# A change to a kernel

A Trainium2 kernel in Tile for eight cores. Each change is traced through the code before it is run; then its result is given, and at the end why.

## The inputs

From the reference program:

~~~python
kernel_name = 'mk_xattn_ffn_d1_seqx_r4_1e1269'
~~~

The reference program's inputs, by name, type and shape, before any split over the cores:

~~~text
x: bfloat16 [4, 512, 512]
ctx_512: bfloat16 [4, 512, 128]
L0_xattn_W0: bfloat16 [8, 128, 64]
L0_xattn_a_self0: bfloat16 [8, 64]
L0_xattn_a_neigh0: bfloat16 [8, 64]
L0_xattn_b0: bfloat16 [8, 64]
L0_xattn_W1: bfloat16 [8, 512, 64]
L0_xattn_a_self1: bfloat16 [8, 64]
L0_xattn_a_neigh1: bfloat16 [8, 64]
L0_xattn_b1: bfloat16 [8, 64]
L0_ffn_gate_up_proj: bfloat16 [4, 512, 1024]
L0_ffn_down_proj: bfloat16 [4, 512, 512]
~~~

## The kernel

This version passes the check below. Lines that stand in the diff are not repeated here, as marked.

~~~python
from concourse import bass, mybir
from concourse.libnrt import (
    TRN2_NUM_CORES_PER_NODE,
    PhysicalAddress,
    get_dma_mask_from_physical,
    logical_to_physical_core_id,
)
from concourse.masks import make_identity
BF = mybir.dt.bfloat16
F32 = mybir.dt.float32
ALU = mybir.AluOpType
ACTF = mybir.ActivationFunctionType
ENG = mybir.EngineType
H = 8
O = 64
MASKV = -10000000000.0
def input_shard_spec():
    pair = ("core_a", "core_b")
    return {"x": (pair, "hbm", None), "ctx_512": (pair, None, None)}
def _route(arm, dst_rank):
    logical = arm.logical
    target = logical - logical % 8 + dst_rank
    phys = logical_to_physical_core_id(target, arm.node_id_4, trn_type="TRN2")
    mask = get_dma_mask_from_physical(arm.pa.phys, phys)
    return PhysicalAddress.from_phys(phys), mask
def kernel(tc, ins, outs):
    nc = tc.nc
    PE, ACT, DVE, POOL, SP = nc.tensor, nc.scalar, nc.vector, nc.gpsimd, nc.sync
    ins = {k: v[tuple(slice(None) for _ in v.shape)] for k, v in ins.items()}
    x, ctx, out = ins["x"], ins["ctx_512"], outs[0]
    out = out[tuple(slice(None) for _ in out.shape)]
    with (
        tc.sbuf_pool(name="const", bufs=1) as cp,
        tc.sbuf_pool(name="work", bufs=2) as wp,
        tc.psum_pool(name="big", bufs=2) as pb,
        tc.psum_pool(name="tp", bufs=2) as pt,
        tc.psum_pool(name="acc", bufs=2) as pa,
    ):
        hT = cp.tile([128, 2, 4, 128], BF, name="hT")
# ... lines 40 to 64 stand in the diff
            for k in range(2):
                SP.dma_start(xm[0:64, :, k, :], xv[0][:, :, bass.ds((own, oth)[k], 256)])
                ACT.dma_start(xm[64:128, :, k, :], xv[1][:, :, bass.ds((owna, otha)[k], 256)])
            brow = cp.tile([128, 2, 512], BF, name="brow")
            DVE.memset(brow[:], 0.0)
            for l in range(2):
                SP.dma_start(
                    brow[0:1, l, :], ins["L0_xattn_b%d" % l].rearrange("h o -> (h o)").unsqueeze(0)
                )
            W1 = cp.tile([128, 4, H, O], BF, name="W1")
            for kc in range(4):
                SP.dma_start(
                    W1[:, kc],
# ... lines 78 to 85 stand in the diff
                SP.dma_start(
                    Wgu[:, e], ins["L0_ffn_gate_up_proj"][e].rearrange("(k p) d -> p k d", p=128)
                )
                SP.dma_start(
                    Wd[:, e], ins["L0_ffn_down_proj"][e].rearrange("(k p) d -> p k d", p=128)
                )
            wa0 = cp.tile([128, 128], BF, name="wa0")
            POOL.memset(wa0[:], 0.0)
            pm = cp.tile([128, 4], F32, name="pm")
# ... lines 95 to 103 stand in the diff
                for c in range(4):
# ... lines 105 to 115 stand in the diff
            aT = cp.tile([128, 32], BF, name="aT")
            DVE.tensor_copy(aT[:], aT_ps[:])
            A = [cp.tile([128, 4, 16], BF, name="A%d" % l) for l in range(2)]
            for l in range(2):
                DVE.tensor_tensor(
                    A[l][:],
                    amask[:].rearrange("p c s h -> p c (s h)"),
# ... lines 123 to 274 stand in the diff
                for arm in tc.SwitchCoreId([ENG.Pool], n=4 * TRN2_NUM_CORES_PER_NODE):
                    r = arm.logical % 8
                    to, mask = _route(arm, r ^ 1)
                    cc.remote_dma(
                        hTm[:, b], hT[:, b], remote_sem=cc.sems[b],
# ... lines 280 to 315 stand in the diff
                    xn[:], x2[:, b, :], mv2[:, 0:1], rstd2[:], op0=ALU.subtract, op1=ALU.mult
                )
# ... lines 318 to 367 stand in the diff
    return get_dma_mask_from_physical(src, arm.pa.phys)
~~~

## The check

Each version is built for the chip and then run in the instruction-level simulator with its race detector on. The run must end, and the outputs must be finite and agree with the reference within bounds. A version can fail by a data race, a semaphore race, a deadlock, NaN or inf, wrong values, a read of memory that it has not written, or a refusal by the build. The simulator fills memory that was never written with NaN and refuses most reads of bytes that still belong to an earlier tile. Tile gives a tile its slot at its first write; tiles of one tag take their slots in the order in which the code first writes them, while other ready work may be reordered; a deadlock over slots is found when the kernel is built.

## Change 1, to the kernel above

~~~diff
--- before.py
+++ after.py
@@ -40,25 +40,27 @@
         hTm = cp.tile([128, 2, 4, 128], BF, name="hTm")
         gath = cp.tile([128, 8, 2, 512], BF, name="gath")
         with tc.collective(
-            replica_groups=[list(range(8))], shared_outs=[hTm[:], gath[:]], sems=4
-        ) as cc:
+            replica_groups=[list(range(8))], shared_outs=[hTm[:], gath[:]], sems=5
+        ) as cc, tc.manual_schedule(engines={ENG.PE, ENG.Activation, ENG.DVE}):
             ident = cp.tile([128, 128], BF, name="ident")
             make_identity(nc, ident[:])
             hf = SP.snap(SP.partition_id() % 2)
             own, oth = hf * 256, 256 - hf * 256
             hfa = ACT.snap(ACT.partition_id() % 2)
             owna, otha = hfa * 256, 256 - hfa * 256
+            a_nat = cp.tile([32, 2, O], BF, name="a_nat")
+            W0 = cp.tile([128, H, O], BF, name="W0")
+            ACT.dma_start(W0[:], ins["L0_xattn_W0"].rearrange("h f o -> f h o"))
+            for k, nm in enumerate(("a_self0", "a_neigh0")):
+                ACT.dma_start(a_nat[8 * k : 8 * k + 8, 0, :], ins["L0_xattn_" + nm])
             ctx_sb = cp.tile([128, 4, 128], BF, name="ctx_sb")
             for k, off in ((0, own), (1, oth)):
                 SP.dma_start(
                     ctx_sb[64 * k : 64 * k + 64, :, :],
                     ctx[0, bass.ds(off, 256), :].rearrange("(g q) f -> g q f", q=4),
                 )
-            W0 = cp.tile([128, H, O], BF, name="W0")
-            ACT.dma_start(W0[:], ins["L0_xattn_W0"].rearrange("h f o -> f h o"))
-            a_nat = cp.tile([32, 2, O], BF, name="a_nat")
-            for k, nm in enumerate(("a_self0", "a_neigh0", "a_self1", "a_neigh1")):
-                POOL.dma_start(a_nat[8 * k : 8 * k + 8, 0, :], ins["L0_xattn_" + nm])
+            for k, nm in enumerate(("a_self1", "a_neigh1")):
+                ACT.dma_start(a_nat[16 + 8 * k : 24 + 8 * k, 0, :], ins["L0_xattn_" + nm])
             xm = cp.tile([128, 2, 2, 256], BF, name="xm")
             x_nat = cp.tile([128, 2, 512], BF, name="x_nat")
             xv = x[0].rearrange("(g b e) c -> e g b c", b=2, e=2)
@@ -78,8 +80,7 @@
                     ins["L0_xattn_W1"][:, 128 * kc : 128 * kc + 128, :].rearrange("h f o -> f h o"),
                 )
             for e2 in range(2):
-                ps = slice(64 * e2, 64 * e2 + 64)
-                SP.dma_start(x_nat[ps, :, :], xv[e2])
+                SP.dma_start(x_nat[64 * e2 : 64 * e2 + 64, :, :], xv[e2])
             Wgu = cp.tile([128, 4, 4, 1024], BF, name="Wgu")
             Wd = cp.tile([128, 4, 4, 512], BF, name="Wd")
             for e in range(4):
@@ -95,9 +96,6 @@
             POOL.memset(pm[:], 0.0)
             for lo, c, val in ((32, 0, 0.2), (0, 1, 1.0), (0, 2, 0.2), (32, 3, 1.0)):
                 POOL.memset(pm[lo : lo + 8, c : c + 1], val)
-            dmask = cp.tile([128, 8], BF, name="dmask")
-            DVE.tensor_tensor(dmask[:], ident[:, 0:8], ident[:, 32:40], op=ALU.add)
-            first = ident[:, 0:1].to_broadcast([128, 128])
             amask = cp.tile([128, 4, 2, 8], BF, name="amask")
             POOL.memset(amask[:], 0.0)
             for h2 in range(2):
@@ -105,11 +103,203 @@
                     POOL.memset(amask[64 * h2 : 64 * h2 + 64, c, :, 2 * c + h2], 1.0)
             mhalf = cp.tile([128, 2], F32, name="mhalf")
             POOL.memset(mhalf[:], -0.5)
+            feat = [cp.tile([128, 4, H, O + 1], BF, name="feat%d" % l) for l in range(2)]
+            POOL.memset(feat[0][:, :, :, O : O + 1], 1.0)
             wa1 = cp.tile([128, 4, 128], BF, name="wa1")
             POOL.memset(wa1[:], 0.0)
-            feat = [cp.tile([128, 4, H, O + 1], BF, name="feat%d" % l) for l in range(2)]
-            for l in range(2):
-                POOL.memset(feat[l][:, :, :, O : O + 1], 1.0)
+            POOL.memset(feat[1][:, :, :, O : O + 1], 1.0)
+            dmask = cp.tile([128, 8], BF, name="dmask")
+            DVE.tensor_tensor(dmask[:], ident[:, 0:8], ident[:, 32:40], op=ALU.add)
+            first = ident[:, 0:1].to_broadcast([128, 128])
+            def wt(W, evac):
+                WT_ps = pt.tile([128, 4, 128], BF, name="WT_ps", tag="tp")
+                for c in range(4):
+                    PE.transpose(
+                        WT_ps[:, c, :], W[:, 2 * c : 2 * c + 2, :].rearrange("p h o -> p (h o)"), ident[:]
+                    )
+                WT = wp.tile([128, 4, 128], BF, name="WT")
+                evac(WT[:], WT_ps[:])
+                return WT
+            def times_a(WT, l, wa, evac):
+                wa_ps = pt.tile([128, 16], F32, name="wa_ps", tag="tp")
+                for c in range(4):
+                    PE.matmul(wa_ps[:], WT[:, c, :], A[l][:, c, :], start=c == 0, stop=c == 3)
+                evac(
+                    wa[:, 0:64].rearrange("p (s k) -> p s k", s=2)[:, :, 0:8],
+                    wa_ps[:].rearrange("p (s k) -> p s k", s=2),
+                )
+            def rstd_of(mv, name):
+                rstd = cp.tile([128, 1], F32, name=name + "_rstd")
+                ve = cp.tile([128, 1], F32, name=name + "_ve")
+                DVE.tensor_scalar(ve[:], mv[:, 1:2], 1e-5, None, op0=ALU.add)
+                POOL.tensor_tensor(rstd[:], ve[:], mhalf[:, 0:1], op=ALU.pow)
+                return rstd
+            M = cp.tile([128, 2, 512], F32, name="M")
+            def mask_stats(b):
+                st = wp.tile([128, 6], F32, name="ln1_st")
+                mv = wp.tile([128, 2], F32, name="ln1_mv")
+                DVE.bn_stats(st[:], xm[:, b].rearrange("p k c -> p (k c)"))
+                DVE.bn_aggr(mv[:], st[:])
+                return mv, rstd_of(mv, "ln1_%d" % b)
+            def mask(b, mv, rstd, eng):
+                ma = wp.tile([128, 1], F32, name="ma")
+                mb = wp.tile([128, 1], F32, name="mb")
+                DVE.tensor_scalar(ma[:], rstd[:], -MASKV, None, op0=ALU.mult)
+                DVE.scalar_tensor_tensor(mb[:], mv[:, 0:1], -1.0, ma[:], op0=ALU.mult, op1=ALU.mult)
+                DVE.tensor_scalar(mb[:], mb[:], MASKV, None, op0=ALU.add)
+                for k in range(2):
+                    eng.tensor_scalar(
+                        M[:, b, 256 * k : 256 * k + 256].rearrange("p (q g) -> p g q", q=4),
+                        xm[:, b, k, :].rearrange("p (g q) -> p g q", q=4),
+                        ma[:], mb[:], op0=ALU.mult, op1=ALU.add,
+                    )
+            def project(l, jc, pieces):
+                f_ps = pt.tile([128, 512], F32, name="f_ps", tag="tp")
+                for k, (wgt, mv) in enumerate(pieces):
+                    PE.matmul(f_ps[:], wgt, mv, start=k == 0, stop=False)
+                PE.matmul(f_ps[:], first, brow[:, l, :], start=False, stop=True)
+                ACT.copy(feat[l][:, jc, :, 0:O], f_ps[:].rearrange("p (h o) -> p h o", h=H))
+            rhs = [cp.tile([128, 512], BF, name="rhs%d" % l) for l in range(2)]
+            lhs = [cp.tile([128, 2, H, 128], BF, name="lhs%d" % l) for l in range(2)]
+            sb = [cp.tile([128, 2, 128], BF, name="sb%d" % l) for l in range(2)]
+            def make_rhs(l, c0, r_ps, eng=DVE):
+                n = r_ps.shape[-1]
+                dst = rhs[l][:, c0 : c0 + n]
+                if eng is ACT:
+                    ACT.activation(dst, r_ps, ACTF.Identity, bias=pm[:, 1:2], scale=pm[:, 0:1])
+                else:
+                    DVE.tensor_scalar(dst, r_ps, pm[:, 0:1], pm[:, 1:2], op0=ALU.mult, op1=ALU.add)
+            def make_sb(l, b, r_ps):
+                DVE.tensor_scalar(
+                    sb[l][:, b, :], r_ps, pm[:, 2:3], pm[:, 3:4], op0=ALU.mult, op1=ALU.add
+                )
+            def make_lhs(l, b, h0, h1, eng):
+                eng.tensor_tensor(
+                    lhs[l][:, b, h0:h1, :],
+                    sb[l][:, b, :].unsqueeze(1).to_broadcast([128, h1 - h0, 128]),
+                    dmask[:, h0:h1].unsqueeze(2).to_broadcast([128, h1 - h0, 128]),
+                    op=ALU.mult,
+                )
+            class Attention:
+                def __init__(self, l, out):
+                    self.l, self.out = l, out
+                    self.zt, self.Rt, self.pt_, self.ot, self.pTs, self.pTp, self.vx = {}, {}, {}, {}, {}, {}, {}
+                def z(self, i):
+                    b, hp = divmod(i, 4)
+                    z_ps = self.zt[i] = pb.tile([128, 2, 512], F32, name="z_ps", tag="big")
+                    for k in range(2):
+                        PE.matmul(
+                            z_ps[:, k, :], lhs[self.l][:, b, 2 * hp + k, :], rhs[self.l][:],
+                            start=True, stop=True,
+                        )
+                def relu(self, i):
+                    R = self.Rt[i] = wp.tile([128, 2, 512], BF, name="R", bufs=2)
+                    ACT.activation(R[:], self.zt[i][:], ACTF.Relu, scale=4.0)
+                def add(self, i):
+                    for k in range(2):
+                        PE.matmul(
+                            self.zt[i][:, k, :], ident[:], self.Rt[i][:, k, :],
+                            start=False, stop=True, skip_group_check=True,
+                        )
+                def soft(self, i, k):
+                    ne = wp.tile([128, 512], F32, name="ne", bufs=4)
+                    nm = wp.tile([128, 1], F32, name="nm", bufs=6)
+                    DVE.tensor_tensor_reduce(
+                        ne[:], self.zt[i][:, k, :], M[:, i // 4, :], scale=-1.0, scalar=3.0e38,
+                        op0=ALU.add, op1=ALU.min, accum_out=nm[:],
+                    )
+                    p = self.pt_[i, k] = wp.tile([128, 512], BF, name="p", bufs=4)
+                    ACT.activation(p[:], ne[:], ACTF.Exp, bias=nm[:], scale=-1.0)
+                def trans(self, i, k):
+                    if k == 0:
+                        self.pTp[i] = pt.tile([128, 2, 4, 128], BF, name="pT_ps", tag="tp")
+                        self.pTs[i] = wp.tile([128, 2, 4, 128], BF, name="pT", bufs=2)
+                    for jc in range(4):
+                        PE.transpose(
+                            self.pTp[i][:, k, jc, :], self.pt_[i, k][:, 128 * jc : 128 * jc + 128], ident[:]
+                        )
+                def evac(self, i, ks=slice(0, 2)):
+                    DVE.tensor_copy(self.pTs[i][:, ks], self.pTp[i][:, ks])
+                def mul(self, i, k):
+                    if i % 2 == 0 and k == 0:
+                        self.ot[i // 2] = pa.tile([128, 4, O + 1], F32, name="o_ps", tag="acc")
+                    h = 2 * (i % 4) + k
+                    for jc in range(4):
+                        PE.matmul(
+                            self.ot[i // 2][:, h % 4, :], self.pTs[i][:, k, jc, :],
+                            feat[self.l][:, jc, h, :], start=jc == 0, stop=jc == 3,
+                        )
+                def norm(self, i, n):
+                    o = self.ot[i // 2][:, 2 * (i % 2) : 2 * (i % 2) + 2 * n]
+                    rinv = wp.tile([128, 4], F32, name="rinv")[:, 0 : 2 * n]
+                    v = wp.tile([128, 4, O], F32, name="v")[:, 0 : 2 * n]
+                    ex = wp.tile([128, 4, O], F32, name="ex")[:, 0 : 2 * n]
+                    DVE.reciprocal(rinv, o[:, :, O])
+                    DVE.tensor_tensor(
+                        v, o[:, :, 0:O], rinv.unsqueeze(2).to_broadcast([128, 2 * n, O]), op=ALU.mult
+                    )
+                    self.vx[i] = (v, ex)
+                def expo(self, i):
+                    v, ex = self.vx[i]
+                    ACT.activation(ex, v, ACTF.Exp)
+                def elu(self, i, n):
+                    v, ex = self.vx[i]
+                    self.out(i // 4, slice(2 * (i % 4), 2 * (i % 4) + 2 * n), v, ex)
+                def start(self):
+                    self.z(0)
+                    self.relu(0)
+                    self.z(1)
+                    self.add(0)
+                def step(self, i, fill=lambda where: None):
+                    if i + 1 < 8:
+                        self.relu(i + 1)
+                    self.soft(i, 0)
+                    fill("a")
+                    self.soft(i, 1)
+                    if i >= 1:
+                        self.trans(i - 1, 1)
+                    if i >= 2:
+                        self.mul(i - 2, 0)
+                        self.mul(i - 2, 1)
+                    if i + 1 < 8:
+                        self.add(i + 1)
+                    if i >= 1:
+                        self.evac(i - 1)
+                    if i >= 3 and i % 2 == 1:
+                        self.norm(i - 3, 2)
+                        self.expo(i - 3)
+                    if i >= 4 and i % 2 == 0:
+                        self.elu(i - 4, 2)
+                    fill("b")
+                    if i + 2 < 8:
+                        self.z(i + 2)
+                    self.trans(i, 0)
+                    fill("c")
+                def drain(self, fill=lambda where: None):
+                    self.evac(7, slice(0, 1))
+                    self.mul(6, 0)
+                    self.mul(6, 1)
+                    self.trans(7, 1)
+                    self.norm(6, 1)
+                    self.expo(6)
+                    self.evac(7, slice(1, 2))
+                    self.mul(7, 0)
+                    self.mul(7, 1)
+                    self.elu(6, 1)
+                    fill("a")
+                    self.norm(7, 1)
+                    self.expo(7)
+                    fill("b")
+                    self.elu(7, 1)
+            cT_ps = pt.tile([128, 4, 128], BF, name="cT_ps", tag="tp")
+            for q in range(4):
+                PE.transpose(cT_ps[:, q, :], ctx_sb[:, q, :], ident[:])
+            ctxT = cp.tile([128, 2, 4, 64], BF, name="ctxT")
+            DVE.tensor_copy(
+                ctxT[:].rearrange("p t q g -> p q t g"),
+                cT_ps[:].rearrange("p q (t g) -> p q t g", t=2),
+            )
+            WT0 = wt(W0, ACT.copy)
             DVE.tensor_copy(a_nat[:, 1, :], a_nat[:, 0, :])
             aT_ps = pt.tile([128, 32], BF, name="aT_ps", tag="tp")
             PE.transpose(aT_ps[:], a_nat[:].rearrange("p d o -> p (d o)"), ident[0:32, 0:32])
@@ -123,152 +313,35 @@
                     aT[:, 16 * l : 16 * l + 16].unsqueeze(1).to_broadcast([128, 4, 16]),
                     op=ALU.mult,
                 )
-            def w_times_a(W, l, wa, evac):
-                WT_ps = pt.tile([128, 4, 128], BF, name="WT_ps", tag="tp")
-                for c in range(4):
-                    PE.transpose(
-                        WT_ps[:, c, :], W[:, 2 * c : 2 * c + 2, :].rearrange("p h o -> p (h o)"), ident[:]
-                    )
-                WT = wp.tile([128, 4, 128], BF, name="WT")
-                evac(WT[:], WT_ps[:])
-                wa_ps = pt.tile([128, 16], F32, name="wa_ps", tag="tp")
-                for c in range(4):
-                    PE.matmul(wa_ps[:], WT[:, c, :], A[l][:, c, :], start=c == 0, stop=c == 3)
-                evac(
-                    wa[:, 0:64].rearrange("p (s k) -> p s k", s=2)[:, :, 0:8],
-                    wa_ps[:].rearrange("p (s k) -> p s k", s=2),
-                )
-            cT_ps = pt.tile([128, 4, 128], BF, name="cT_ps", tag="tp")
-            for q in range(4):
-                PE.transpose(cT_ps[:, q, :], ctx_sb[:, q, :], ident[:])
-            ctxT = cp.tile([128, 2, 4, 64], BF, name="ctxT")
-            DVE.tensor_copy(
-                ctxT[:].rearrange("p t q g -> p q t g"),
-                cT_ps[:].rearrange("p q (t g) -> p q t g", t=2),
-            )
-            w_times_a(W0, 0, wa0[:], DVE.tensor_copy)
-            def rstd_of(mv, name):
-                rstd = cp.tile([128, 1], F32, name=name + "_rstd")
-                ve = cp.tile([128, 1], F32, name=name + "_ve")
-                DVE.tensor_scalar(ve[:], mv[:, 1:2], 1e-5, None, op0=ALU.add)
-                POOL.tensor_tensor(rstd[:], ve[:], mhalf[:, 0:1], op=ALU.pow)
-                return rstd
-            M = cp.tile([128, 2, 512], F32, name="M")
-            for b in range(2):
-                st = wp.tile([128, 6], F32, name="ln1_st")
-                mv = wp.tile([128, 2], F32, name="ln1_mv")
-                DVE.bn_stats(st[:], xm[:, b].rearrange("p k c -> p (k c)"))
-                DVE.bn_aggr(mv[:], st[:])
-                rstd = rstd_of(mv, "ln1_%d" % b)
-                ma = wp.tile([128, 1], F32, name="ma")
-                mb = wp.tile([128, 1], F32, name="mb")
-                DVE.tensor_scalar(ma[:], rstd[:], -MASKV, None, op0=ALU.mult)
-                DVE.scalar_tensor_tensor(mb[:], mv[:, 0:1], -1.0, ma[:], op0=ALU.mult, op1=ALU.mult)
-                DVE.tensor_scalar(mb[:], mb[:], MASKV, None, op0=ALU.add)
-                for k in range(2):
-                    (DVE if b == 0 else POOL).tensor_scalar(
-                        M[:, b, 256 * k : 256 * k + 256].rearrange("p (q g) -> p g q", q=4),
-                        xm[:, b, k, :].rearrange("p (g q) -> p g q", q=4),
-                        ma[:], mb[:], op0=ALU.mult, op1=ALU.add,
-                    )
-            def project(l, jc, pieces):
-                f_ps = pb.tile([128, 512], F32, name="f_ps", tag="big")
-                for k, (wt, mv) in enumerate(pieces):
-                    PE.matmul(f_ps[:], wt, mv, start=k == 0, stop=False)
-                PE.matmul(f_ps[:], first, brow[:, l, :], start=False, stop=True)
-                ACT.copy(feat[l][:, jc, :, 0:O], f_ps[:].rearrange("p (h o) -> p h o", h=H))
-            def scores(l, rows):
-                rhs = cp.tile([128, 512], BF, name="rhs%d" % l)
-                lhs = cp.tile([128, 2, H, 128], BF, name="lhs%d" % l)
-                sb = cp.tile([128, 2, 128], BF, name="sb%d" % l)
-                for t in range(2):
-                    r_ps = rows(t)
-                    if t == 0:
-                        DVE.tensor_scalar(
-                            sb[:].rearrange("p b i -> p (b i)"), r_ps, pm[:, 2:3], pm[:, 3:4],
-                            op0=ALU.mult, op1=ALU.add,
-                        )
-                        for b, eng in ((0, DVE), (1, POOL)):
-                            for g in range(2):
-                                eng.tensor_tensor(
-                                    lhs[:, b, 4 * g : 4 * g + 4, :],
-                                    sb[:, b, :].unsqueeze(1).to_broadcast([128, 4, 128]),
-                                    dmask[:, 4 * g : 4 * g + 4].unsqueeze(2).to_broadcast([128, 4, 128]),
-                                    op=ALU.mult,
-                                )
-                    DVE.tensor_scalar(
-                        rhs[:, 256 * t : 256 * t + 256], r_ps, pm[:, 0:1], pm[:, 1:2],
-                        op0=ALU.mult, op1=ALU.add,
-                    )
-                return lhs, rhs
-            def attend(l, b, lhs, rhs, emit):
-                for hp in range(4):
-                    z_ps = pb.tile([128, 2, 512], F32, name="z_ps", tag="big")
-                    for k in range(2):
-                        PE.matmul(
-                            z_ps[:, k, :], lhs[:, b, 2 * hp + k, :], rhs[:], start=True, stop=True
-                        )
-                    R = wp.tile([128, 2, 512], BF, name="R", bufs=3)
-                    ACT.activation(R[:], z_ps[:], ACTF.Relu, scale=4.0)
-                    for k in range(2):
-                        PE.matmul(
-                            z_ps[:, k, :], ident[:], R[:, k, :],
-                            start=False, stop=True, skip_group_check=True,
-                        )
-                    pT_ps = pt.tile([128, 2, 4, 128], BF, name="pT_ps", tag="tp")
-                    pT = wp.tile([128, 2, 4, 128], BF, name="pT", bufs=3)
-                    if hp % 2 == 0:
-                        o_ps = pa.tile([128, 4, O + 1], F32, name="o_ps", tag="acc")
-                    for k in range(2):
-                        h = 2 * hp + k
-                        ne = wp.tile([128, 512], F32, name="ne", bufs=4)
-                        nm = wp.tile([128, 1], F32, name="nm", bufs=6)
-                        DVE.tensor_tensor_reduce(
-                            ne[:], z_ps[:, k, :], M[:, b, :], scale=-1.0, scalar=3.0e38,
-                            op0=ALU.add, op1=ALU.min, accum_out=nm[:],
-                        )
-                        p = wp.tile([128, 512], BF, name="p", bufs=4)
-                        ACT.activation(p[:], ne[:], ACTF.Exp, bias=nm[:], scale=-1.0)
-                        for jc in range(4):
-                            PE.transpose(pT_ps[:, k, jc, :], p[:, 128 * jc : 128 * jc + 128], ident[:])
-                    DVE.tensor_copy(pT[:], pT_ps[:])
-                    for k in range(2):
-                        h = 2 * hp + k
-                        for jc in range(4):
-                            PE.matmul(
-                                o_ps[:, h % 4, :], pT[:, k, jc, :], feat[l][:, jc, h, :],
-                                start=jc == 0, stop=jc == 3,
-                            )
-                    if hp % 2 == 1:
-                        rinv = wp.tile([128, 4], F32, name="rinv")
-                        DVE.reciprocal(rinv[:], o_ps[:, :, O])
-                        v = wp.tile([128, 4, O], F32, name="v")
-                        DVE.tensor_tensor(
-                            v[:], o_ps[:, :, 0:O], rinv[:].unsqueeze(2).to_broadcast([128, 4, O]),
-                            op=ALU.mult,
-                        )
-                        ex = wp.tile([128, 4, O], F32, name="ex")
-                        ACT.activation(ex[:], v[:], ACTF.Exp)
-                        DVE.tensor_scalar(ex[:], ex[:], 1.0, -1.0, op0=ALU.min, op1=ALU.add)
-                        emit(hp // 2, v, ex)
+            times_a(WT0, 0, wa0[:], DVE.tensor_copy)
             cflat = ctxT[:].rearrange("p t q g -> p (t q g)")
             W0f = W0[:].rearrange("p h o -> p (h o)")
-            def rows0(t):
-                r_ps = pt.tile([128, 256], F32, name="r_ps", tag="tp")
-                PE.matmul(r_ps[:], wa0[:], cflat[:, 256 * t : 256 * t + 256], start=True, stop=True)
-                return r_ps[:]
-            lhs0, rhs0 = scores(0, rows0)
+            r_ps = pb.tile([128, 512], F32, name="r_ps", tag="big")
+            PE.matmul(r_ps[:], wa0[:], cflat, start=True, stop=True)
+            make_sb(0, 0, r_ps[:, 0:128])
+            make_rhs(0, 0, r_ps[:], ACT)
+            make_lhs(0, 0, 0, 2, DVE)
+            mv_0, rstd_0 = mask_stats(0)
+            make_lhs(0, 0, 2, 4, DVE)
+            make_sb(0, 1, r_ps[:, 128:256])
+            make_lhs(0, 0, 4, 8, POOL)
+            mask(0, mv_0, rstd_0, DVE)
+            mv_1, rstd_1 = mask_stats(1)
+            make_lhs(0, 1, 0, 4, POOL)
+            make_lhs(0, 1, 4, 8, POOL)
+            hb = [cp.tile([128, H, O], BF, name="hb%d" % b) for b in range(2)]
+            def out0(b, hs, v, ex):
+                DVE.tensor_scalar(ex, ex, 1.0, -1.0, op0=ALU.min, op1=ALU.add)
+                DVE.tensor_tensor(hb[b][:, hs, :], v, ex, op=ALU.max)
+            at0 = Attention(0, out0)
+            at0.start()
             for jc in range(4):
                 project(0, jc, [(cflat[:, 128 * jc : 128 * jc + 128], W0f)])
-            for kc in range(4):
-                w_times_a(W1[:, kc], 1, wa1[:, kc, :], ACT.copy)
-            for b in range(2):
-                hb = wp.tile([128, 2, 4, O], BF, name="hb")
-                def emit0(half, v, ex):
-                    DVE.tensor_tensor(hb[:, half], v[:], ex[:], op=ALU.max)
-                attend(0, b, lhs0, rhs0, emit0)
+            hh = (hT, hTm)
+            W1f = [W1[:, kc].rearrange("p h o -> p (h o)") for kc in range(4)]
+            def send_h(b):
                 hT_ps = pt.tile([128, 4, 128], BF, name="hT_ps", tag="tp")
-                hflat = hb[:].rearrange("p a h o -> p (a h o)")
+                hflat = hb[b][:].rearrange("p h o -> p (h o)")
                 for kc in range(4):
                     PE.transpose(hT_ps[:, kc, :], hflat[:, 128 * kc : 128 * kc + 128], ident[:])
                 DVE.tensor_copy(hT[:, b], hT_ps[:])
@@ -280,36 +353,65 @@
                         pid=to.pnc, routing_id=to.rid, dma_engine_mask=mask,
                     )
                 cc.wait_inc(cc.sems[b], 16, acquire=[hTm[:, b]])
-            hh = (hT, hTm)
-            W1f = [W1[:, kc].rearrange("p h o -> p (h o)") for kc in range(4)]
-            def rows1(t):
-                r_ps = pt.tile([128, 256], F32, name="r_ps", tag="tp")
-                for b in range(2):
-                    for kc in range(4):
-                        PE.matmul(
-                            r_ps[:, 128 * b : 128 * b + 128], wa1[:, kc, :], hh[t][:, b, kc, :],
-                            start=kc == 0, stop=kc == 3,
-                        )
-                return r_ps[:]
-            lhs1, rhs1 = scores(1, rows1)
-            for b in range(2):
-                for t in range(2):
-                    project(1, 2 * t + b, [(hh[t][:, b, kc, :], W1f[kc]) for kc in range(4)])
+            def rows1(t, b):
+                r_ps = pt.tile([128, 128], F32, name="r_ps1", tag="tp")
+                for kc in range(4):
+                    PE.matmul(
+                        r_ps[:], wa1[:, kc, :], hh[t][:, b, kc, :], start=kc == 0, stop=kc == 3
+                    )
+                if t == 0:
+                    make_sb(1, b, r_ps[:])
+                make_rhs(1, 256 * t + 128 * b, r_ps[:])
+            def feat1(t, b):
+                project(1, 2 * t + b, [(hh[t][:, b, kc, :], W1f[kc]) for kc in range(4)])
+            WT1 = {}
+            def fill0(i):
+                def fill(where):
+                    if where == "c" and i < 4:
+                        WT1[i] = wt(W1[:, i], DVE.tensor_copy if i else ACT.copy)
+                        times_a(WT1[i], 1, wa1[:, i, :], DVE.tensor_copy)
+                    if where == "b" and i == 0:
+                        mask(1, mv_1, rstd_1, POOL)
+                    if where == "c" and i == 6:
+                        send_h(0)
+                    if where == "c" and i == 7:
+                        rows1(0, 0)
+                        make_lhs(1, 0, 0, 4, POOL)
+                        make_lhs(1, 0, 4, 8, POOL)
+                return fill
+            for i in range(8):
+                at0.step(i, fill0(i))
+            def drain0(where):
+                if where == "a":
+                    feat1(0, 0)
+                    rows1(1, 0)
+                if where == "b":
+                    feat1(1, 0)
+            at0.drain(drain0)
+            send_h(1)
+            rows1(0, 1)
+            feat1(0, 1)
+            make_lhs(1, 1, 0, 4, POOL)
+            make_lhs(1, 1, 4, 8, POOL)
+            rows1(1, 1)
             x2 = cp.tile([128, 2, 512], F32, name="x2")
+            xm1 = cp.tile([128, 2, 512], F32, name="xm1")
             obuf = cp.tile([128, 2, 512], BF, name="obuf")
+            st2 = cp.tile([128, 2, 4, 6], F32, name="st2")
             ov = out.rearrange("b (hf g bl e) c -> e bl g (b hf) c", hf=2, bl=2, e=2)
-            for b in range(2):
-                st2 = wp.tile([128, 2, 6], F32, name="st2")
-                def emit1(half, v, ex):
-                    cols = slice(256 * half, 256 * half + 256)
-                    DVE.tensor_tensor(v[:], v[:], ex[:], op=ALU.max)
-                    DVE.tensor_tensor(
-                        x2[:, b, cols], v[:].rearrange("p h o -> p (h o)"), x_nat[:, b, cols], op=ALU.add
-                    )
-                    DVE.bn_stats(st2[:, half, :], x2[:, b, cols])
-                attend(1, b, lhs1, rhs1, emit1)
+            def out1(b, hs, v, ex):
+                cols = slice(64 * hs.start, 64 * hs.stop)
+                vf = v.rearrange("p h o -> p (h o)")
+                ef = ex.rearrange("p h o -> p (h o)")
+                DVE.tensor_tensor(vf, vf, x_nat[:, b, cols], op=ALU.add)
+                DVE.scalar_tensor_tensor(ef, ef, 1.0, xm1[:, b, cols], op0=ALU.min, op1=ALU.add)
+                DVE.tensor_tensor(x2[:, b, cols], vf, ef, op=ALU.max)
+                for q in range(hs.start // 2, hs.stop // 2):
+                    DVE.bn_stats(st2[:, b, q, :], x2[:, b, 128 * q : 128 * q + 128])
+            xT, yp = {}, {}
+            def ffn_norm(b):
                 mv2 = wp.tile([128, 2], F32, name="mv2")
-                DVE.bn_aggr(mv2[:], st2[:].rearrange("p a s -> p (a s)"))
+                DVE.bn_aggr(mv2[:], st2[:, b].rearrange("p a s -> p (a s)"))
                 rstd2 = rstd_of(mv2, "ln2_%d" % b)
                 xn = wp.tile([128, 512], BF, name="xn")
                 DVE.tensor_scalar(
@@ -318,50 +420,84 @@
                 xT_ps = pt.tile([128, 4, 128], BF, name="xT_ps", tag="tp")
                 for kc in range(4):
                     PE.transpose(xT_ps[:, kc, :], xn[:, 128 * kc : 128 * kc + 128], ident[:])
-                xT = wp.tile([128, 4, 128], BF, name="xT")
-                DVE.tensor_copy(xT[:], xT_ps[:])
-                y_ps = pa.tile([128, 512], F32, name="y_ps", tag="acc")
-                for e2 in range(2):
-                    e = 2 * b + e2
-                    g_ps = pb.tile([128, 8, 64], F32, name="g_ps", tag="big")
-                    for d in range(8):
-                        for kc in range(4):
-                            PE.matmul(
-                                g_ps[:, d, :],
-                                Wgu[:, e, kc, 128 * d : 128 * d + 128],
-                                xT[:, kc, 64 * e2 : 64 * e2 + 64],
-                                start=kc == 0, stop=kc == 3,
-                            )
-                    th = wp.tile([128, 4, 64], F32, name="th")
-                    ACT.activation(th[:], g_ps[:, 0:4, :], ACTF.Tanh, scale=0.5)
-                    DVE.scalar_tensor_tensor(
-                        th[:], th[:], 1.0, g_ps[:, 0:4, :], op0=ALU.add, op1=ALU.mult
-                    )
-                    it = wp.tile([128, 4, 64], BF, name="it")
-                    DVE.scalar_tensor_tensor(
-                        it[:], th[:], 0.5, g_ps[:, 4:8, :], op0=ALU.mult, op1=ALU.mult
-                    )
+                xT[b] = wp.tile([128, 4, 128], BF, name="xT")
+                DVE.tensor_copy(xT[b][:], xT_ps[:])
+            def ffn_up(b, e2):
+                e = 2 * b + e2
+                g_ps = pt.tile([128, 8, 64], F32, name="g_ps", tag="tp")
+                for d in range(8):
                     for kc in range(4):
                         PE.matmul(
-                            y_ps[64 * e2 : 64 * e2 + 64, :], it[:, kc, :], Wd[:, e, kc, :],
+                            g_ps[:, d, :],
+                            Wgu[:, e, kc, 128 * d : 128 * d + 128],
+                            xT[b][:, kc, 64 * e2 : 64 * e2 + 64],
                             start=kc == 0, stop=kc == 3,
                         )
-                DVE.tensor_tensor(obuf[:, b, :], y_ps[:], x2[:, b, :], op=ALU.add)
+                th = wp.tile([128, 4, 64], F32, name="th")
+                ACT.activation(th[:], g_ps[:, 0:4, :], ACTF.Tanh, scale=0.5)
+                DVE.scalar_tensor_tensor(
+                    th[:], th[:], 1.0, g_ps[:, 0:4, :], op0=ALU.add, op1=ALU.mult
+                )
+                it = wp.tile([128, 4, 64], BF, name="it")
+                DVE.scalar_tensor_tensor(
+                    it[:], th[:], 0.5, g_ps[:, 4:8, :], op0=ALU.mult, op1=ALU.mult
+                )
+                return it
+            def ffn_down(b, e2, it):
+                e = 2 * b + e2
+                ps = slice(64 * e2, 64 * e2 + 64)
+                if e2 == 0:
+                    yp[b] = pa.tile([128, 512], F32, name="y_ps", tag="acc")
+                for kc in range(4):
+                    PE.matmul(
+                        yp[b][ps, :], it[:, kc, :], Wd[:, e, kc, :], start=kc == 0, stop=kc == 3
+                    )
+                DVE.tensor_tensor(obuf[ps, b, :], yp[b][ps, :], x2[ps, b, :], op=ALU.add)
+            def gather(piece, b, es):
+                ps = slice(64 * es[0], 64 * es[-1] + 64)
+                sem = cc.sems[2 + piece]
                 for arm in tc.SwitchCoreId([ENG.Pool, ENG.SP], n=4 * TRN2_NUM_CORES_PER_NODE):
                     r = arm.logical % 8
                     if r == 0:
+                        for e2 in es:
+                            hs = slice(64 * e2, 64 * e2 + 64)
+                            SP.dma_start(ov[e2, b][:, 0:1], obuf[hs, b : b + 1, :])
                         total = sum(bin(_route_mask(arm, s)).count("1") for s in range(1, 8))
-                        cc.wait_inc(cc.sems[2 + b], total, acquire=[gath[:, :, b, :]])
-                        for e2 in range(2):
-                            ps = slice(64 * e2, 64 * e2 + 64)
-                            SP.dma_start(ov[e2, b][:, 0:1], obuf[ps, b : b + 1, :])
-                            SP.dma_start(ov[e2, b][:, 1:8], gath[ps, 1:8, b, :])
+                        cc.wait_inc(sem, total, acquire=[gath[ps, :, b, :]])
+                        for e2 in es:
+                            hs = slice(64 * e2, 64 * e2 + 64)
+                            SP.dma_start(ov[e2, b][:, 1:8], gath[hs, 1:8, b, :])
                     else:
                         to, mask = _route(arm, 0)
                         cc.remote_dma(
-                            gath[:, r, b, :], obuf[:, b, :], remote_sem=cc.sems[2 + b],
+                            gath[ps, r, b, :], obuf[ps, b, :], remote_sem=sem,
                             pid=to.pnc, routing_id=to.rid, dma_engine_mask=mask,
                         )
+            at1 = Attention(1, out1)
+            POOL.tensor_scalar(xm1[:], x_nat[:], 1.0, -1.0, op0=ALU.mult, op1=ALU.add)
+            at1.start()
+            feat1(1, 1)
+            def fill1(i):
+                def fill(where):
+                    if where == "c" and i == 6:
+                        ffn_norm(0)
+                return fill
+            for i in range(8):
+                at1.step(i, fill1(i))
+            def drain1(where):
+                if where == "a":
+                    its = [ffn_up(0, e2) for e2 in range(2)]
+                    drain1.its = its
+                if where == "b":
+                    for e2 in range(2):
+                        ffn_down(0, e2, drain1.its[e2])
+            at1.drain(drain1)
+            gather(0, 0, (0, 1))
+            ffn_norm(1)
+            its = [ffn_up(1, e2) for e2 in range(2)]
+            for e2 in range(2):
+                ffn_down(1, e2, its[e2])
+                gather(1 + e2, 1, (e2,))
 def _route_mask(arm, src_rank):
     base = arm.logical - arm.logical % 8
     src = logical_to_physical_core_id(base + src_rank, arm.node_id_4, trn_type="TRN2")
~~~

### Trace

1. Hunks in order.
- Collective: `sems=4` becomes 5, and `tc.manual_schedule(engines={PE, Activation, DVE})` is added.
- Loads: the `W0` and `a_nat` DMAs move to the ACT queue; the `x_nat` slice is written inline.
- Setup: `dmask`, `first` and the `feat` memsets are reordered.
- Helpers: new `wt`, `times_a`, `mask_stats`, `mask`, `make_rhs`, `make_sb`, `make_lhs`. `project` moves its `f_ps` from tag `big` to `tp`.
- New `class Attention`, with `z`, `relu`, `add`, `soft`, `trans`, `evac`, `mul`, `norm`, `expo`, `elu`, `start`, `step`, `drain`. It replaces `attend`.
- Layer 0: `r_ps` goes to tag `big`; `hb` becomes two tiles in `cp`; `send_h`, `rows1`, `feat1` and `fill0` are new.
- Layer 1: `xm1`, the enlarged `st2`, `out1`, and the FFN split into `ffn_norm`, `ffn_up`, `ffn_down`; `gather` uses `sems[2..4]`.

2. PSUM space. Tag `big` holds [128,2,512] F32, 4 KiB, so 2 banks times 2 bufs is 4. Tag `tp` is at most 2 KiB (`pT_ps`, `f_ps`, `g_ps`), so 2 banks. Tag `acc` is 1 bank times 2. The total is 8 banks, and the Trainium skill's PSUM page gives 8 per partition. It fits.

3. Do the loads cover `a_nat`? `a_nat[8*k : 8*k+8, 0, :]` with k=0,1 fills rows 0-15, and `a_nat[16+8*k : 24+8*k, 0, :]` fills 16-31. All 32 rows are written, in the same order of names. `DVE.tensor_copy(a_nat[:, 1, :], a_nat[:, 0, :])` fills the second half before the transpose.

4. With PE, ACT and DVE in code order, can tag `big` lock? `r_ps` takes slot 0 and `z(0)` slot 1. `z(1)` needs `r_ps` released. Its readers are `make_sb(0,0)`, `make_rhs` and `make_sb(0,1)`, all before `at0.start()`. In step i, `z(i+2)` needs the tile of `z(i)`, whose last reader is `soft(i,1)`, earlier in the same step. The `add(i+1)` and `relu(i+1)` issued before it concern the other slot. No cycle.

5. Can tag `tp` lock? At the end of step 0, `trans(0,0)` takes one slot and keeps it until `evac(0)` in step 1. Fill "c" then writes `WT_ps`, evacuated by ACT, then `wa_ps`. With slots taken from a free pool, `wa_ps` takes the one that `WT_ps` released, so the held `pT_ps(0)` does no harm. Step 3 repeats this: `evac(2)` frees a slot before `trans(3,0)`, and `WT_ps` uses the other. In step 6, `trans(6,0)` holds one and `hT_ps` takes the slot freed by `evac(5)`. In step 7, `trans(7,0)` holds one and `r_ps1` takes that of `evac(6)`. In the drain, both halves of `pT_ps(7)` are evacuated before fill "a" asks for `f_ps`. No cycle.

6. Tag `acc`: `ot[0]` opens in step 2 at `mul(0,0)` and is last read by `norm(0,2)` in step 3. `ot[1]` opens in step 4, and `ot[2]` in step 6 needs `ot[0]`, already free. `ot[3]` opens in the drain at `mul(6,0)` and needs `ot[1]`, read by `norm(2,2)` in step 5. `y_ps` in layer 1 comes in fill "b", after `norm(7,1)`. No cycle.

7. SBUF rotations. `pT` with 2 bufs: `evac(2)` in step 3 needs `pT(0)`, read by `mul(0,·)` in step 2. `p` with 4 bufs: `p(2,0)` needs `p(0,0)`, read in step 0. `v` and `ex` with 2 bufs: each is consumed by an `elu` before reuse, provided that `elu` exists. This calls for a list of the `elu` calls.

8. Does every `norm` have its `elu`? In `step`: `if i >= 3 and i % 2 == 1: self.norm(i - 3, 2)`.
- i=3 gives norm(0), i=5 norm(2), i=7 norm(4).

And `if i >= 4 and i % 2 == 0: self.elu(i - 4, 2)`.
- i=4 gives elu(0), i=6 elu(2); elu(4) would need i=8.

The loop is `for i in range(8)`, so i stops at 7. In `drain` the calls are `norm(6,1)`, `expo(6)`, `elu(6,1)`, `norm(7,1)`, `expo(7)`, `elu(7,1)`. No `elu(4, 2)` stands there.

9. Is it called elsewhere? `fill0(i)` runs `wt`, `times_a`, `mask`, `send_h(0)`, `rows1` and `make_lhs`. `drain0` runs `feat1` and `rows1`. `fill1` and `drain1` run only FFN parts. None calls `elu` or `out0`. So the `v` and `ex` of i=4 are computed and dropped.

10. Which bytes does it leave? `elu(i,n)` calls `self.out(i // 4, slice(2*(i%4), 2*(i%4)+2*n), v, ex)`.
- elu(0,2): b=0, heads 0-4.
- elu(2,2): b=0, heads 4-8.
- elu(6,1): b=1, heads 4-6.
- elu(7,1): b=1, heads 6-8.

(Each range is half-open.) The only write to `hb` is `DVE.tensor_tensor(hb[b][:, hs, :], v, ex, op=ALU.max)`. So `hb[0]` is full, and `hb[1][:, 0:4, :]`, flat columns 0-255, is written by nobody. `hb1` is its own tile in `const` with bufs=1; no memset precedes it.

11. Who reads it? After `at0.drain(drain0)` comes `send_h(1)`: `PE.transpose(hT_ps[:, kc, :], hflat[:, 128*kc : 128*kc+128], ident[:])`. kc=0 and kc=1 read columns 0-255, exactly the unwritten ones. This is a read of never-written SBUF on every core and every schedule. The bytes hold NaN in the simulator, and they would go on into `hT[:, 1]`, the peer's `hTm[:, 1]`, `rows1(0,1)` and `feat1(0,1)`.

12. Same omission in layer 1: `out1` never runs for b=1, heads 0-3, so `x2[:, 1, 0:256]` and `st2[:, 1, 0:2]` are unwritten when `ffn_norm(1)` reads them. It is met later.

13. Remaining places, briefly. `send_h(0)` at i=6 follows elu(2,2), so `hb[0]` is complete. `ffn_norm(0)` at i=6 likewise finds all four `st2[:, 0, q]`. `sems[0..4]` fit `sems=5`, each piece with its own semaphore: 0 and 1 for `hTm`, 2 to 4 for `gath`. In `add`, `start=False` follows the `start=True` of `z` on the same bank with nothing between on that bank, so accumulation holds under the page's `has_written` rule. `out1` uses min(ex,1)+(x-1) and max with v+x, which equals the old form.

14. Weighing. The slot orders close without a cycle, so the build is expected to finish. The certain fault is the missing `elu(4, 2)`. The forecast is a failure at `send_h(1)`, reading `hb[1][:, 0:4, :]`, which no instruction wrote. NaN would be the symptom of the same fault, and the read itself is met first.

Verdict before the run: it reads memory that it has not written, or goes out of bounds (chance of passing: 3 in 100).

### Result

The version produced NaN or inf.

~~~text
concourse.bass_interp.WorkerFailure: Worker process crashed during simulation: 1 (exit code 1), 2 (exit code 1), 7 (exit code 1), 8 (exit code 1)
Worker 1 raised bass_rust.NonfiniteError: hT_ps_1217 has 32768 nan elements, 50%
(The other workers' errors are in this exception's `raised`, and on stderr.)
~~~

## Trying a fix

Step 10 found it. `hT_ps` holds 128 × 4 × 128 = 65536 elements; the 32768 NaN are the two 128-column blocks `kc` 0 and 1, which `send_h(1)` transposes from the unwritten `hb[1][:, 0:4, :]`. The absent `elu(4, 2)` must precede `send_h(1)` in layer 0 and `ffn_norm(1)` in layer 1, which read what it writes.

~~~diff
--- before.py
+++ after.py
@@ -278,4 +278,5 @@
                 def drain(self, fill=lambda where: None):
                     self.evac(7, slice(0, 1))
+                    self.elu(4, 2)
                     self.mul(6, 0)
                     self.mul(6, 1)
~~~

The added call writes heads 0 to 3 of `hb[1]` and, in layer 1, columns 0 to 255 of `x2[:, 1]` with their two `st2` entries. It waits only for `expo(4)`, already issued in step 7, and comes before `norm(7, 1)` needs the two-slot `v` and `ex` again. It takes no new space. The main risk is a second fault in layer 1 or the three-piece gather, which the NaN stopped short of; the slot orders and semaphore counts there appear sound. Chance of passing: 86 in 100.

The patched version passed the check.

The run confirms the repair in build and simulator; no chip ran the patched version. It cures the fault: the missing heads are stored in both layers through the one `drain`. It gives up no part of the change, and the code shows no other place to mend. The hunks of change 1 passed together; none was tested alone.

## Why change 1 failed

The rule, from the check's text, is that every byte that reaches a result must be written before it is read; here that means every `norm` and `expo` needs the `elu` that stores its result. Before the change, `attend` called `emit` after every odd `hp`, in the same pass that computed `v` and `ex`, so no group of heads could be skipped.

On a chip (not run) there is harm: those heads would be whatever SBUF held, since no instruction stores the computed result.

The trace in hindsight. The forecast was right about the cause: steps 8 to 10 decided it by listing the `elu` calls, and step 11 named the reader and its two pieces. The reported share of NaN agrees with two of four pieces, though it does not say which two.

Four statements are false. Step 1: "the `W0` and `a_nat` DMAs move to the ACT queue"; `W0` was already on `ACT.dma_start` and only moves earlier, while `a_nat` leaves `POOL`. Step 1 also calls `rows1` new; the old code had a `rows1(t)`, which the change rewrites. Step 13: "with nothing between on that bank"; `relu` reads the bank between `z` and `add`. No other matmul comes between on it, and a ScalarE read does not change the `has_written` bits, so the conclusion stands. Step 14: "the read itself is met first"; the read was let through, and the check stopped on NaN in `hT_ps`, which the step had called the symptom. The verdict therefore named the wrong kind of failure.

Step 12's second fault, in layer 1, is real in the failing code. The patched version lacks it, because both layers use the same `drain`. The pass also bears out, for the build and the simulator, that the slot orders of steps 4 to 7 do not lock.

To carry over. When a loop is turned into a software pipeline whose stages lag by different amounts, list for each stage the indices served by the steady loop and by the drain, and check that every index gets the stage that stores its result.
